# A change to a kernel

A Trainium2 kernel in Tile. Each change is traced through the code before it is run; then its result is given, and at the end why.

## The inputs

The reference program's inputs, by name, type and shape:

~~~text
x: float32 [12500, 64]
src: int32 [212500]
dst: int32 [212500]
edge_attr_8: float32 [212500, 8]
edge_type_16: int32 [212500]
L0_gnn_weight: float32 [16, 64, 64]
L1_gnn_W1: float32 [136, 64]
L1_gnn_b1: float32 [64]
L1_gnn_W2: float32 [64, 64]
L1_gnn_b2: float32 [64]
~~~

## The kernel

This version passes the check below. Parts that the changes do not touch are left out, as marked.

~~~python
from contextlib import ExitStack, contextmanager
import numpy as np
import concourse.bacc as bacc
import concourse.bass as bass
import concourse.tile as tile
from concourse import mybir
from concourse._compat import with_exitstack
from concourse.bass_utils import run_bass_kernel_spmd
from concourse.masks import make_identity, make_upper_triangular
F32 = mybir.dt.float32
BF16 = mybir.dt.bfloat16
I32 = mybir.dt.int32
# ... lines 13 to 15 left out
ENG = mybir.EngineType
PSUM = bass.MemoryType.PSUM
DRAM = bass.MemoryType.DRAM
P = 128
N = 12500
D = 64
R = 16
EA = 8
E = 212500
EPS = 1e-5
NB = -(-N // P)
# ... lines 27 to 32 left out
NT = 1664
EP = NT * P
PAD_DST = N
DA = D + 1
G = 4
W = 40
WT = 12
RW = R * WT
# ... lines 41 to 51 left out
PARTS = EP // (P * ROW)
UPTO = [0, 188, 384, 580, 776, 972, 1168, 1364, 2 * -(-NTC // 2)]
PMAX = max(b - a for a, b in zip(UPTO, UPTO[1:]))
EC = EP - N + P * 8 // 5 + 7
# ... lines 56 to 58 left out
LPARTS = EP // (P * LROW)
# ... lines 60 to 65 left out
def turns(lag, n, early=lambda g: 0):
    most, least = lag
    of = {}
    for g in range(n):
        of.setdefault(max(early(g), g + max(least, min(most, most - (g - (n - 40)) // 4))), []).append(g)
    return of
NW = NB * P + W
BS = 2
GS2 = 17
SLACK = 2
SN = BS * P
NFIN = NB // BS + 1
BLOCKS = [(BS * k, BS) for k in range(NFIN - 2)] + [(NB - 2, 1), (NB - 1, 1)]
NREG = NFIN - 3
FIN = [-(-GS2 * (k + 1) // 2) + SLACK - 1 for k in range(NREG)] + [408, 412, NGR - 1]
STEP = [sum(f < g for f in FIN) for g in range(NGR)]
FIN1 = [8 * (k + 1) + SLACK - 1 for k in range(NREG)] + [384, 388, NGC - 1]
STEP1 = [sum(f < g for f in FIN1) for g in range(NGC)]
def bounds():
    least, most = [(0, 0)], [(0, 0)]
    for k in range(NFIN - 1):
        b0, nb = BLOCKS[k]
        end = (b0 + nb) * P
        x = (FIN1[k] + 1) * G * P
        least.append((x + end, end))
        ahead = end + AHEAD - WT
        if x + ahead < E:
            most.append((x + ahead, ahead))
        x = (FIN[k] + 1) * G * P
        least.append((x, end))
        most.append((min(x, E) - 1, end + AHEAD2 - W))
    for c in range(1, PARTS):
        most.append((c * P * ROW, c * P * ROW - UPTO[c] * P))
    for q in range(1, LPARTS):
# ... lines 100 to 108 stand in the diff
NG = NT // P
SB = 8
NS = -(-((EP + NB * (P - 1)) // P) // SB) * SB
NSB = NS // SB
CH = 17
assert NSB % CH == 0
JT = -(-NS // P)
REC = 4 + EA
def bc(ap, axis, n, shape):
    return ap.unsqueeze(axis).to_broadcast(shape)
@with_exitstack
def gnn_kernel(
    ctx: ExitStack, tc, x, src, dst, etype, attr, src_t, dst_t, attr_t, rows_c, rows_l, first, last, step_t, step_c, least, most, w_rel, w1, b1, w2, b2, out
):
    nc = tc.nc
    V, S, G_, T = nc.vector, nc.scalar, nc.gpsimd, nc.tensor
    keep = ctx.enter_context(tc.tile_pool(name="keep", bufs=1))
# ... lines 126 to 133 stand in the diff
    ident = keep.tile([P, P], F32, name="ident")
    make_identity(nc, ident)
    iota_n = keep.tile([P, P], F32, name="iota_n")
    G_.iota(iota_n, pattern=[[1, P]], base=0, channel_multiplier=0, allow_small_or_imprecise_dtypes=True)
    eps = keep.tile([P, 1], F32, name="eps")
    V.memset(eps, EPS)
    x_sb = keep.tile([P, NB * D], F32, name="x_sb")
# ... lines 141 to 145 left out
        if b0 + LB == NB:
            V.memset(x3[:, NB - 1, :], 0.0)
            Q.dma_start(x3[:tail, NB - 1, :], x[(NB - 1) * P :])
    flag = keep.tile([1, 1], I32, name="flag")
    NCK = 3 * PARTS + 4 * LPARTS + 3
    odds = keep.tile([P, NCK], F32, name="odds")
    V.memset(odds, 0.0)
# ... lines 153 to 167 stand in the diff
        rs = pool.tile([P, 2, nb], F32, name=f"{name}_rs")
        for k in range(nb):
            V.bn_stats(st[:, k, :], x_b[:, k, :])
        for k in range(nb):
            V.bn_aggr(mv[:, k, :], st[:, k, :])
        S.activation(rs[:, 0, :], mv[:, :, 1], AF.Sqrt, bias=eps, scale=1.0)
        V.reciprocal(rs[:, 1, :], rs[:, 0, :])
        return mv, rs[:, 1, :]
    def layer_norm(pool, b0, nb, name):
# ... lines 177 to 179 left out
        V.tensor_tensor(h, x3[:, b0 : b0 + nb, :], bc(mv[:, :, 0], 2, D, shape), op=ALU.subtract)
        V.scalar_tensor_tensor(h, h, 0.0, bc(rs, 2, D, shape), op0=ALU.max, op1=ALU.mult)
        return h
    def load_front(pool):
# ... lines 184 to 187 left out
        for k, nb in enumerate(FRONT):
# ... lines 189 to 195 left out
    def front(pool, xf):
        for k, nb in enumerate(FRONT):
# ... lines 198 to 200 left out
            off = pool.tile([P, nb], F32, name="r_off")
            last = V.scalar_tensor_tensor(off, mv[:, :, 0], -1.0, rs, op0=ALU.mult, op1=ALU.mult)
            on_s = nb * 4 // 5 if nb >= LB // 2 else nb
            for k in range(on_s):
                S.activation(x_b[:, k, :], x_b[:, k, :], AF.Relu, bias=off[:, k : k + 1], scale=rs[:, k : k + 1])
            if on_s < nb:
                v = slice(on_s, nb)
                shape = [P, nb - on_s, D]
                V.tensor_tensor(x_b[:, v, :], x_b[:, v, :], bc(mv[:, v, 0], 2, D, shape), op=ALU.subtract)
                V.scalar_tensor_tensor(x_b[:, v, :], x_b[:, v, :], 0.0, bc(rs[:, v], 2, D, shape), op0=ALU.max, op1=ALU.mult)
            nc.sync.dma_start(h_rows.rearrange("(p j) c -> p j c", p=P)[:, j0 : j0 + nb, :], x_b)
            yield last
    def in_order():
        with ExitStack() as c2:
            own = c2.enter_context(tc.tile_pool(name="own", bufs=1))
            land = c2.enter_context(tc.tile_pool(name="land", bufs=14))
            c3 = c2.enter_context(ExitStack())
            prep = c3.enter_context(tc.tile_pool(name="prep", bufs=2))
# ... lines 219 to 234 left out
            V_, S_, T_, Q_, P_ = (InOrder(e) for e in (V, S, T, nc.sync, G_))
# ... lines 236 to 240 left out
            def first_of(rows, Q):
                d = prep.tile([P // 2, 2], I32, name="r_first")
                Q.dma_start(d, rows[:, 0, :1].rearrange("(h p) o -> p (h o)", h=2))
# ... lines 244 to 248 left out
            tables = [own.tile([P, RH, SN + AHEAD], F32, name=f"table{k}") for k in range(2)]
            src_c = own.tile([P, UPTO[-1]], I32, name="src_c")
            rsel = own.tile([P, RH], F32, name="rsel")
            G_.iota(rsel, pattern=[[2, RH]], base=0, channel_multiplier=0, allow_small_or_imprecise_dtypes=True)
            V.tensor_single_scalar(rsel[D:], rsel[D:], 1.0, op=ALU.add)
            place_c = own.tile([P // 2, PARTS, 2], F32, name="place_c")
# ... lines 255 to 261 left out
            none = own.tile([1, NB * P - N], F32, name="none")
            G_.memset(none, -1.0)
            G_.dma_start(t_loop[N:, :].rearrange("n o -> o n"), none)
            wrel = own.tile([P, RH, D], F32, name="wrel")
            for k in range(2):
                G_.dma_start(wrel[k * D : (k + 1) * D], w_rel[k::2].rearrange("r i o -> i r o"))
            local = own.tile([P, NT], F32, name="local")
            sums = [own.tile([DA, SN + AHEAD2], F32, name=f"sums{k}") for k in range(2)]
            first_row = own.tile([1, NGR], I32, name="first_row")
            G_.dma_start(first_row, first.unsqueeze(0))
            src_i = own.tile([P, NT], I32, name="src_i")
            place_row = own.tile([1, NGR], I32, name="place_row")
            G_.dma_start(place_row, step_t[::G].unsqueeze(0))
            w1ab = own.tile([P, 2, D], F32, name="w1ab")
            for k in range(2):
                G_.dma_start(w1ab[k * D : (k + 1) * D], w1[: 2 * D].rearrange("(k i) o -> i k o", k=2))
            b1_bc = own.tile([P, D], F32, name="b1_bc")
            G_.dma_start(b1_bc, b1.unsqueeze(0).to_broadcast([P, D]))
# ... lines 280 to 310 stand in the diff
                f = prep.tile([n, RB], I32, name="local_f", bufs=1)
                o = prep.tile([n, RB, G * P], BF16, name="local_o", bufs=1)
                Q_.dma_start(d, dst[:EP].rearrange("(n g e) -> n g e", n=n, g=RB))
                Q_.dma_start(f, first.rearrange("(n g) -> n g", n=n))
                yield from rest(8)
                for g in range(RB):
                    V_.tensor_tensor(o[:, g, :], d[:, g, :], f[:, g : g + 1].to_broadcast([n, G * P]), op=ALU.subtract)
                    yield
                Q_.dma_start(dst_l.rearrange("(n g) e -> n g e", n=n), o)
                Q_.dma_start(src_i, src_t)
                for t in sums:
                    V_.memset(t, 0.0)
                V_.tensor_scalar(first_row, first_row, 0.0, float(N), op0=ALU.max, op1=ALU.min)
                V_.tensor_tensor(place_row, first_row, place_row, op=ALU.subtract)
                yield
                V_.tensor_scalar(place_row, place_row, 0.0, float(SN + AHEAD2 - W), op0=ALU.max, op1=ALU.min)
                yield
            def locals_of(c):
                n = NT // NCH
                cs = slice(c * n, (c + 1) * n)
                d = prep.tile([P, n], I32, name="local_e", bufs=1)
                f = prep.tile([P, n // G], I32, name="local_w", bufs=1)
                Q_.dma_start(d, dst_t[:, cs])
                Q_.dma_start(f, first[c * n // G : (c + 1) * n // G].unsqueeze(0).to_broadcast([P, n // G]))
                yield from rest(8)
                V_.tensor_tensor(
                    local[:, cs].rearrange("p (g k) -> p g k", k=G),
                    d.rearrange("p (g k) -> p g k", k=G),
# ... lines 339 to 363 stand in the diff
                few = prep.tile([P, 1], F32, name="c_few")
                rows, firsts = rows
                at = prep.tile([P // 2, 2], F32, name="c_at")
                to = prep.tile([P // 2, 2], I32, name="c_to")
                f = prep.tile([P, 3, WIN + 1], F32, name="c_f", bufs=1)
                v = prep.tile([P, WIN], I32, name="c_v", bufs=1)
                move = prep.tile([P, WIN], I32, name="c_move", bufs=1)
                w = prep.tile([P, CL, 2], I32, name="c_out")
                dst_w, src_w, typ_w = rows[:, 0, :], rows[:, 1, :WIN], rows[:, 2, :WIN]
                past, m, word = f[:, 0, :], f[:, 1, :WIN], f[:, 2, :WIN]
                V.tensor_copy(d0, dst_w[:, :1])
                V.tensor_scalar(past, dst_w, d0, None, op0=ALU.subtract)
                yield
                V.tensor_tensor(m, past[:, 1:], past[:, :WIN], op=ALU.is_equal)
                V.tensor_tensor(m, m, past[:, :WIN], op=ALU.mult)
                yield
                V.tensor_scalar(word, typ_w, 1.0, 0.0, op0=ALU.add, op1=ALU.max)
                V.tensor_scalar(word, word, float(R + 1), float(SRC), op0=ALU.min, op1=ALU.mult)
                yield
                V.tensor_tensor(word, word, src_w, op=ALU.add)
                V.scalar_tensor_tensor(v, m, float(MOVE), word, op0=ALU.mult, op1=ALU.add)
                yield
                V.tensor_single_scalar(next(odds_of), past[:, WIN - 1 : WIN], float(WIN - 1 - CL), op=ALU.is_gt)
                V.tensor_single_scalar(few, past[:, ROW : ROW + 1], float(ROW - CL), op=ALU.is_lt)
                V.scalar_tensor_tensor(
                    next(odds_of), dst_w[:, ROW : ROW + 1], float(N), few, op0=ALU.is_lt, op1=ALU.mult
                )
                V.tensor_tensor(at, place_c[:, c, :], firsts, op=ALU.subtract)
                V.tensor_scalar(at, at, 0.0, float(EC - CL), op0=ALU.max, op1=ALU.min)
                V.tensor_single_scalar(to, at, 2.0, op=ALU.mult)
# ... lines 394 to 403 left out
                yield from rest(8)
                yield from store(edges_c, to, w.rearrange("p c k -> p (c k)"), rest)
            def store(table, to, rows, rest, pause=16):
                for half in range(2):
                    P_.indirect_dma_start(
                        out=table[:, :],
                        out_offset=bass.IndirectOffsetOnAxis(ap=to[:, half : half + 1], axis=0),
                        in_=rows[half * P // 2 : (half + 1) * P // 2],
                        in_offset=None,
                    )
                    yield from rest(pause)
            def load_loops(q):
                w = prep.tile([P, 3, LWIN + 1], I32, name="l_in", bufs=1)
                Q_.dma_start(w, rows_l[q])
                return w, first_of(rows_l[q], Q_)
            def loops(q, rows, pauses=(8, 16)):
                d0 = prep.tile([P, 1], F32, name="l_d0")
                few = prep.tile([P, 1], F32, name="l_few")
                rows, firsts = rows
                to = prep.tile([P // 2, 2], I32, name="l_to")
# ... lines 424 to 426 left out
                dst_w, src_w, typ_w = rows[:, 0, :], rows[:, 1, :LWIN], rows[:, 2, :LWIN]
                past, ends, key, typ = f[:, 0, :], f[:, 1, :LWIN], f[:, 2, :LWIN], f[:, 3, :LWIN]
                V_.tensor_copy(d0, dst_w[:, :1])
                V_.tensor_scalar(past, dst_w, d0, None, op0=ALU.subtract)
                yield
                V_.tensor_tensor(ends, past[:, 1:], past[:, :LWIN], op=ALU.subtract)
# ... lines 433 to 435 left out
                V_.tensor_scalar(key, past[:, :LWIN], -32.0, 32.0 * 64, op0=ALU.mult, op1=ALU.add)
                yield
                V_.scalar_tensor_tensor(key, typ, float(R + 1), key, op0=ALU.min, op1=ALU.add)
                yield
                V_.scalar_tensor_tensor(key, ends, 1.0, key, op0=ALU.is_equal, op1=ALU.mult)
                yield
                own_w = slice(0, LROW)
                V_.scalar_tensor_tensor(
                    typ[:, own_w], ends[:, own_w], -1.0, ends[:, own_w], op0=ALU.add, op1=ALU.mult, accum_out=next(odds_of)
# ... lines 445 to 480 left out
            def codes(c, q, row, psA, V, S, T, rest):
# ... lines 482 to 524 left out
                S.copy(code[:, :nt].rearrange("p (r i) -> p i r", i=2), turned[:, 1, :, :n])
# ... lines 526 to 528 left out
            def take(bank):
                while bank:
                    yield
                bank.append(1)
            def gather(table, idx, g, last):
                t = land.tile([P, G, D], F32, name="rows")
                tiles = [i for i in range(G) if g * G + i < last]
                for i in tiles:
                    k = g * G + i
                    P_.indirect_dma_start(
# ... lines 539 to 541 left out
                        in_offset=bass.IndirectOffsetOnAxis(ap=idx[:, k : k + 1], axis=0),
                    )
                return t, len(tiles)
            def relations(code, k, n):
                off = wk.tile([P, G, RW], BF16, name="off_r")
                oh = wk.tile([P, G, RW], F32, name="oh_r", bufs=L1_PE[0] + 2)
                for i in range(n):
                    S_.activation(off[:, i, :], iota_s, AF.Abs, bias=code[:, k + i : k + i + 1])
                S_.activation(oh[:, :n, :], off[:, :n, :], AF.Relu, bias=1.0, scale=-1.0)
                return oh
            def windows(row, k, top, engine, n=RG):
                with behind(engine.engine):
                    _, vals = nc.values_load_multi_w_load_instructions(
# ... lines 555 to 561 left out
            def go_on(k):
                n = BLOCKS[k][1] * P
                S_.copy(tables[(k + 1) % 2][:, :, :AHEAD], tables[k % 2][:, :, n : n + AHEAD])
            def finish(k, psA):
                t = tables[k % 2]
                b0, nb = BLOCKS[k]
                long = nb == BS
                if long:
                    yield from rest(2)
                pT = psA.tile([P, BS, D], F32, name="pT", bufs=1)
                for b in range(nb):
                    for r in range(RH):
                        T_.matmul(
# ... lines 575 to 582 left out
                yield from rest(4)
# ... lines 584 to 594 left out
                S_.activation(rs[:, 0, :], mv[:, :, 1], AF.Sqrt, bias=eps, scale=1.0)
                V_.tensor_tensor(h, x_b, bc(mv[:, :, 0], 2, D, [P, nb, D]), op=ALU.subtract)
                yield from rest(2)
                V_.reciprocal(rs[:, 1, :], rs[:, 0, :])
                V_.scalar_tensor_tensor(h, h, 0.0, bc(rs[:, 1, :], 2, D, [P, nb, D]), op0=ALU.max, op1=ALU.mult)
                yield from rest(3)
                hT_p = psA.tile([P, P], F32, name="pab", bufs=2)
                rows = nb * D
                T_.transpose(hT_p[:rows, :], h.rearrange("p k d -> p (k d)"), ident)
                yield from rest(2)
                hT = wk.tile([P, P], F32, name="hT")
# ... lines 606 to 640 stand in the diff
                n = min(b0 + 2, NB) - b0
                yield from some(tables[k % 2], AHEAD if k else 0, b0, n, psA)
            def some(t, at, b0, n, psA):
                if n <= 0:
                    return
                assert (b0 + n) * P <= LOOPS_UPTO[len(stored)]
                rows = slice(b0 * P, (b0 + n) * P)
                h = prep.tile([P, BS, D], F32, name="b_h", bufs=3)
                rel = prep.tile([P, BS * P], F32, name="b_rel", bufs=3)
                Q_.dma_start(h[:, :n], h_rows[rows, :].rearrange("(b p) d -> p b d", p=P))
                Q_.dma_start(rel[:, : n * P], t_loop[rows, :].rearrange("n o -> o n").to_broadcast([P, n * P]))
                yield from rest(12)
                yield from take(bank)
                turned = psA.tile([P, BS * P], F32, name="hT", bufs=1)
                for i in range(n):
                    for half in range(2):
                        T_.matmul(
# ... lines 658 to 663 left out
                yield from rest(2)
                for r in range(RH):
                    V_.scalar_tensor_tensor(
# ... lines 667 to 671 left out
                        op1=ALU.mult,
# ... lines 673 to 676 left out
            def verdict(psA):
# ... lines 678 to 683 left out
                Q_.dma_start(span[:, 0, :], first.rearrange("(n g) -> n g", g=G))
                Q_.dma_start(span[:, 1, :], last.rearrange("(n g) -> n g", g=G))
                Q_.dma_start(lim[:, 0, :, : len(LEAST)], least.unsqueeze(0))
                Q_.dma_start(lim[:, 1, :, : len(MOST)], most.unsqueeze(0))
                V_.memset(one, 1.0)
                yield from rest(8)
                V_.scalar_tensor_tensor(
                    bad, span[:, 1, :], -float(W), span[:, 0, :], op0=ALU.add, op1=ALU.is_ge,
                    accum_out=next(odds_of)[: NGR // G],
                )
                for k, (n, op) in enumerate(((len(LEAST), ALU.is_lt), (len(MOST), ALU.is_gt))):
                    V_.scalar_tensor_tensor(
                        bad_l[:, :n], lim[:, k, 0, :n], 0.0, lim[:, k, 1, :n], op0=ALU.add, op1=op,
                        accum_out=next(odds_of)[:1],
# ... lines 698 to 701 left out
                yield from rest(4)
                all_p = psA.tile([1, 1], F32, name="pab", bufs=2)
                T_.matmul(all_p, lhsT=one, rhs=count, start=True, stop=True)
                yield from rest(4)
                V_.tensor_copy(flag, all_p)
                yield
            def chain(*parts):
                for part in parts:
                    yield from part
            def prepare(c, psA):
                rows = load_rows(c, Q_)
                yield from rest(6)
                yield from compact(c, rows, V_, rest)
                yield from rest(16)
                q, row = load_tiles(c, Q_)
                yield from rest(10)
                yield from codes(c, q, row, psA, V_, S_, T_, rest)
            def more_loops(q):
                rows = load_loops(q)
                yield from rest(8)
                yield from loops(q, rows)
            def beside_part(c, psA):
                if c + 1 < PARTS:
                    yield from prepare(c + 1, psA)
# ... lines 726 to 728 left out
                    yield from local_targets()
                    yield from weights_of_attributes()
                yield from locals_of(c)
                if c + 1 == PARTS:
                    yield from verdict(psA)
            def first_layer(psA, loops_0):
                first_loops = loops(0, loops_0, (12, 4))
# ... lines 736 to 747 stand in the diff
                def products(g, i):
                    for half in range(2):
                        T_.matmul(
                            pa_of[g][half * D : (half + 1) * D, i, :],
                            lhsT=rows_of[g][:, i, :],
                            rhs=oh_of[g][:, i, half * HW : (half + 1) * HW],
                            start=True,
                            stop=True,
                        )
                def add(a, i):
                    k = a * G + i
                    if i < n_of[a]:
                        ca, ka = part_of(a)
                        ka += i
                        if ka % RG == 0:
                            n = min(RG, UPTO[ca + 1] - UPTO[ca] - ka)
                            at.update(enumerate(windows(codes_of[ca][1], ka, SN + AHEAD - WT, V_, n), k))
                        to = tables[STEP1[a] % 2][:, :, bass.ds(at.pop(k), WT)]
                        V_.tensor_tensor(to, to, pa_of[a][:, i, :].rearrange("p (r n) -> p r n", r=RH), op=ALU.add)
                at = {}
                for it in range(NGC + L1_ADD[1]):
                    g = it
                    if g < NGC:
                        c, kc = part_of(g)
                        if kc == 0:
# ... lines 773 to 783 stand in the diff
                    for g in of_oh.get(it, []):
                        c, kc = part_of(g)
                        oh_of[g] = relations(codes_of[c][0], kc, n_of[g])
                    if it < BEGIN:
                        for _ in range(G):
                            next(first_loops, None)
                        if it == BEGIN - 2:
                            for _ in first_loops:
                                pass
                            first_begin = [begin(0, psA), some(tables[0], SN, BS, 1, psA), begin(1, psA)]
                            for part in first_begin:
                                next(part)
                        if it == BEGIN - 1:
                            for _ in chain(*first_begin):
                                pass
                    now, adds = of_pe.get(it, []), of_add.get(it, [])
                    for g in now:
                        pa_of[g] = psA.tile([P, G, HW], F32, name="pa", bufs=4)
                    for j in range(max(len(now), len(adds))):
                        for i in range(G):
                            if j < len(now) and i < n_of[now[j]]:
                                products(now[j], i)
                            if j >= len(adds):
                                continue
                            a = adds[j]
                            add(a, i)
                            for _ in range(1 if a <= FIN1[NREG - 1] else 2 if a <= FIN1[NFIN - 2] else 3):
# ... lines 811 to 818 stand in the diff
                                pass
                            for _ in fresh:
                                next(coming, None)
                            if k + 1 < NFIN:
                                go_on(k)
                            open_step = finish(k, psA)
# ... lines 825 to 832 stand in the diff
            def results(k, ps):
                (b0, nb), t = BLOCKS[k], sums[k % 2]
                po = ps.tile([P, BS, D], F32, name="po", bufs=1)
                for i in range(nb):
                    T_.matmul(po[:, i, :], lhsT=t[:, i * P : (i + 1) * P], rhs=w2b, start=True, stop=True)
                if nb == BS:
                    yield from rest(3)
                o = wk2.tile([P, BS, D], F32, name="o", bufs=3)
# ... lines 841 to 843 left out
                if nb == BS:
                    yield
                if b0 == NB - 1:
                    S_.dma_start(out[b0 * P :], o[:tail, 0, :])
                else:
                    S_.dma_start(
# ... lines 850 to 852 left out
            def second_layer(ps):
                iota_p = ps.tile([P, W], F32, name="iota_p", bufs=1)
                V_.tensor_copy(iota_p, iota_s[:, :W])
                open_step = iter(())
                a_of, n_of, oh_of, pz_of, hid_of, pa_of = {}, {}, {}, {}, {}, {}
                at, at_b = {}, {}
                of_z, of_hid, of_pe, of_add = (turns(lag, NGR) for lag in (L2_Z, L2_HID, L2_PE, L2_ADD))
                for it in range(NGR + L2_ADD[1]):
                    g = it
                    if g < NGR:
# ... lines 863 to 901 stand in the diff
                            hid_of[g] = wk2.tile([P, G, D], F32, name="z", bufs=3)
                            V_.tensor_tensor(hid_of[g][:, :n, :], pz_of.pop(g)[:, :n, :], a_of.pop(g)[:, :n, :], op=ALU.add)
                    for g in of_hid.get(it, []):
                        n = n_of[g]
                        if n:
                            z = hid_of[g]
                            hid_of[g] = hid[g % NHID]
                            S_.activation(hid_of[g][:, :n, :D], z[:, :n, :], AF.Relu)
                            oh_of[g] = wk2.tile([P, G, W], F32, name="oh", bufs=5)
                            V_.tensor_tensor(
                                oh_of[g][:, :n, :],
                                bc(local[:, g * G : g * G + n], 2, W, [P, n, W]),
                                bc(iota_p, 1, n, [P, n, W]),
                                op=ALU.is_equal,
                            )
                    for g in of_pe.get(it, []):
                        n = n_of[g]
                        if n:
                            if g % 4 == 0:
                                pa = ps.tile([DA, 4, W], F32, name="pa", bufs=2)
                            pa_of[g] = pa[:, g % 4, :]
                            r, o = hid_of.pop(g), oh_of.pop(g)
                            for i in range(n):
                                T_.matmul(pa_of[g], lhsT=r[:, i, :], rhs=o[:, i, :], start=(i == 0), stop=(i == n - 1))
                    next(open_step, None)
                    for g in of_add.get(it, []):
                        if n_of[g]:
                            if g % RG == 0:
                                at.update(enumerate(windows(place_row, g, SN + AHEAD2 - W, V_), g))
                            to = sums[STEP[g] % 2][:, bass.ds(at.pop(g), W)]
                            V_.tensor_tensor(to, to, pa_of.pop(g), op=ALU.add)
                        if g in FIN:
                            k = FIN.index(g)
                            for _ in open_step:
                                pass
# ... lines 937 to 939 left out
                            open_step = results(k, ps)
                for _ in open_step:
                    pass
            with tc.tile_pool(name="own_ps1", bufs=1, space=PSUM) as psA:
                h_of = front(fr, xf)
                for _ in range(2):
                    next(h_of)
                for _ in compact(0, rows_0, V, lambda n: ()):
                    pass
                q, row = load_tiles(0, nc.sync)
                for _ in range(3):
                    next(h_of)
                for _ in codes(0, q, row, psA, V, S, T, lambda n: ()):
                    pass
                loops_0 = load_loops(0)
                for last_front in h_of:
                    pass
                last_ins[V] = last_front
                c4.close()
                wk = c3.enter_context(tc.tile_pool(name="first_wk", bufs=2))
                first_layer(psA, loops_0)
            c3.close()
            wk2 = c2.enter_context(tc.tile_pool(name="second_wk", bufs=2))
            last_ins.clear()
            with tc.tile_pool(name="own_ps2", bufs=1, space=PSUM) as psB:
                second_layer(psB)
    def in_any_order():
        for b0 in range(0, NB, XB):
            load_x(b0, nc.sync)
        with ExitStack() as c0:
            rel_rows = dram.tile([NB * P, R * D], F32, name="rel_rows")
            rel_table = rel_rows.rearrange("n (r d) -> (n r) d", r=R)
            recs = dram.tile([P * NS, REC], I32, name="recs")
            blk_dram = dram.tile([2, P * JT], I32, name="blk_dram")
# ... lines 974 to 976 left out
            with ExitStack() as c1:
                big = c1.enter_context(tc.tile_pool(name="p1big", bufs=1))
                wk = c1.enter_context(tc.tile_pool(name="p1wk", bufs=2))
# ... lines 980 to 1072 left out
                def relation_products(b):
# ... lines 1074 to 1090 left out
                    rows = wk.tile([P, R * D], F32, name="rows", bufs=3)
# ... lines 1092 to 1100 left out
                        at = wk.tile([P, CB * OB, EA], F32, name="at")
# ... lines 1102 to 1184 left out
            def block_offsets(sb, k, engine):
                w = (D, DA)[k]
                _, vals = nc.values_load_multi_w_load_instructions(
# ... lines 1188 to 1194 left out
            with ExitStack() as c2:
                wk = c2.enter_context(tc.tile_pool(name="p2wk", bufs=2))
                ps = c2.enter_context(tc.tile_pool(name="p2ps", bufs=3, space=PSUM))
                for sb in range(NSB):
# ... lines 1199 to 1207 left out
                    for i in range(SB):
                        to = x_sb[:, bass.ds(at_x[i], D)]
                        V.tensor_tensor(to, to, pa[:, i, :], op=ALU.add)
            late = c0.enter_context(tc.tile_pool(name="late", bufs=1))
# ... lines 1212 to 1216 left out
            w1c = late.tile([SB * EA, SB, D], F32, name="w1c")
# ... lines 1218 to 1220 left out
            b1_bc = late.tile([P, D], F32, name="b1_bc")
# ... lines 1222 to 1225 left out
            with ExitStack() as c3:
                wk = c3.enter_context(tc.tile_pool(name="p3wk", bufs=2))
                ps = c3.enter_context(tc.tile_pool(name="p3ps", bufs=2, space=PSUM))
                LB = 14
                for b0 in range(0, NB, LB):
                    h = layer_norm(wk, b0, LB, "s")
                    a_st = wk.tile([P, LB, D], F32, name="a_st")
                    for b in range(0, LB, 2):
# ... lines 1234 to 1238 left out
                        pab = ps.tile([P, 2, 2, D], F32, name="pab")
# ... lines 1240 to 1255 left out
            with ExitStack() as c4:
                wk = c4.enter_context(tc.tile_pool(name="p4wk", bufs=2))
                ps1 = c4.enter_context(tc.tile_pool(name="p4ps1", bufs=1, space=PSUM))
                ps = c4.enter_context(tc.tile_pool(name="p4ps", bufs=2, space=PSUM))
# ... lines 1260 to 1262 left out
                for sb in range(NSB):
# ... lines 1264 to 1274 left out
                    ohT = wk.tile([P, SB, P], F32, name="ohT")
# ... lines 1276 to 1280 left out
                    at_b = block_offsets(sb, 0, ENG.PE)
# ... lines 1282 to 1290 left out
                    for q in range(2):
# ... lines 1292 to 1294 left out
                        for i in range(4):
                            to = agg[:, bass.ds(at_g[q * 4 + i], DA)]
                            V.tensor_tensor(to, to, pg[:, i, :], op=ALU.add)
            with ExitStack() as c5:
                wk = c5.enter_context(tc.tile_pool(name="p5wk", bufs=3))
                ps = c5.enter_context(tc.tile_pool(name="p5ps", bufs=2, space=PSUM))
# ... lines 1301 to 1322 left out
def kernel(x, src, dst, edge_attr_8, edge_type_16, L0_gnn_weight, L1_gnn_W1, L1_gnn_b1, L1_gnn_W2, L1_gnn_b2):
# ... lines 1324 to 1331 left out
    src_p, typ_p, attr_p = padded(src, 0, len(dst_p)), padded(edge_type_16, -1, len(dst_p)), padded(edge_attr_8, 0)
    def rows(parts, row, width):
        order = np.arange(parts * P).reshape(parts, P // 2, 2).transpose(0, 2, 1).reshape(-1)
        at = order[:, None] * row + np.arange(width + 1)
# ... lines 1336 to 1339 left out
        at, limit = np.array(of, np.int32).T
# ... lines 1341 to 1378 left out
~~~

## The check

Each version is built for the chip and then run in the instruction-level simulator with its race detector on. The run must end, and the outputs must be finite and agree with the reference within bounds. A version can fail by a data race, a semaphore race, a deadlock, NaN or inf, wrong values, a read of memory that it has not written, or a refusal by the build. The simulator fills memory that was never written with NaN and refuses most reads of bytes that still belong to an earlier tile. Tile gives a tile its slot at its first write; tiles of one tag take their slots in the order in which the code first writes them, while other ready work may be reordered; a deadlock over slots is found when the kernel is built. The race detector takes semaphore waits and drains, with what follows from them, as order. Queue order serves between TensorE's matmuls and transposes, except in the row-tile case below; on another engine it does not order a compute instruction's write after an earlier compute instruction's read, whatever the distance. It also counts as data races, when nothing orders them, two engines on one PSUM bank and 32-partition quadrant, reads included; two matmuls from different row tiles of one tiling mode into one bank and quadrant; and two Pool instructions in which different Q7 cores both read or both write the same 16 partitions, the cores being counted from each operand's start partition. A wait on an engine's compute instruction covers its earlier compute instructions. Most reads of SBUF or PSUM bytes last written under another tensor's name are refused, padding included.

## Change 1, to the kernel above

~~~diff
--- before.py
+++ after.py
@@ -100,9 +100,8 @@
         least.append((q * P * LROW, LOOPS_UPTO[q]))
     return least, most
 LEAST, MOST = bounds()
-W3 = 3 * W
-A9 = 9 * EA
-ACH = 512
+WE = W + EA
+NBW = 10
 RG = 8
 RB = 4
 NCH = 8
@@ -126,8 +125,7 @@
     dram = ctx.enter_context(tc.tile_pool(name="dram", bufs=1, space=DRAM))
     h_rows = dram.tile([NB * P, D], F32, name="h_rows")
     a_rows = dram.tile([NB * P, D], F32, name="a_rows")
-    b_rows = dram.tile([NW, 3 * D], BF16, name="b_rows")
-    attr_p = dram.tile([3, EA, EP], BF16, name="attr_p")
+    b_rows = dram.tile([NW, D], F32, name="b_rows")
     dst_l = dram.tile([NGR, G * P], BF16, name="dst_l")
     edges_c = dram.tile([EC * 2, 1], I32, name="edges_c")
     t_loop = dram.tile([NB * P, 1], F32, name="t_loop")
@@ -153,15 +151,8 @@
     odds_of = iter([odds[:, k : k + 1] for k in range(NCK)])
     iota_s = keep.tile([P, RW], F32, name="iota_s")
     G_.iota(iota_s, pattern=[[1, RW]], base=0, channel_multiplier=0, allow_small_or_imprecise_dtypes=True)
-    neg_w = keep.tile([W3, 1], F32, name="neg_w")
+    neg_w = keep.tile([W, 1], F32, name="neg_w")
     G_.iota(neg_w, pattern=[[0, 1]], base=0, channel_multiplier=-1, allow_small_or_imprecise_dtypes=True)
-    for k in (2, 1):
-        part_k = keep.tile([W3, 1], F32, name=f"part{k}")
-        V.tensor_scalar(part_k, neg_w, -float(k * W), float(W), op0=ALU.is_le, op1=ALU.mult)
-        if k == 2:
-            part_2 = part_k
-    V.tensor_tensor(part_k, part_k, part_2, op=ALU.add)
-    V.tensor_tensor(neg_w, neg_w, part_k, op=ALU.add)
     def stats(pool, x_b, nb, name):
         st = pool.tile([P, nb, 6], F32, name=f"{name}_st")
         mv = pool.tile([P, nb, 2], F32, name=f"{name}_mv")
@@ -280,31 +271,21 @@
             w2b = own.tile([DA, D], F32, name="w2b")
             G_.dma_start(w2b[:D, :], w2)
             G_.dma_start(w2b[D:DA, :], b2.unsqueeze(0))
-            w1c = own.tile([EA, D], F32, name="w1c")
-            w1c_p = own.tile([EA, 3, D], BF16, name="w1c_p")
-            w1c_9 = own.tile([A9, D], BF16, name="w1c_9")
+            b_win = [own.tile([WE, D], F32, name=f"b_win{k}") for k in range(NBW)]
             NHID = 6
             hid = [own.tile([P, G, DA], F32, name=f"hid{k}") for k in range(NHID)]
             for t in hid:
                 G_.memset(t[:, :, D:], 1.0)
-            zero = own.tile([W, 3 * D], BF16, name="zero")
+            zero = own.tile([W, D], F32, name="zero")
             G_.memset(zero, 0.0)
             G_.dma_start(b_rows[NB * P :, :], zero)
             def rest(n):
                 for _ in range(n):
                     yield
             def weights_of_attributes():
-                Q_.dma_start(w1c, w1[2 * D :])
-                yield from rest(8)
-                for j in range(3):
-                    S_.copy(w1c_p[:, j, :], w1c)
+                for t in b_win:
+                    Q_.dma_start(t[W:, :], w1[2 * D :])
                     yield
-                    if j < 2:
-                        V_.tensor_tensor(w1c, w1c, w1c_p[:, j, :], op=ALU.subtract)
-                    for k in range(3):
-                        r = (3 * j + k) * EA
-                        Q_.dma_start(w1c_9[r : r + EA, :], w1c_p[:, j, :])
-                        yield
             def local_targets():
                 n = NGR // RB
                 d = prep.tile([n, RB, G * P], I32, name="local_d", bufs=1)
@@ -339,25 +320,6 @@
                     bc(f, 2, G, [P, n // G, G]),
                     op=ALU.subtract,
                 )
-                yield
-            def attributes(c):
-                k = P // EA
-                cols = lambda t: t.rearrange("i (k e) -> i k e", k=k)[:, :, c * ACH : (c + 1) * ACH]
-                a = wk.tile([P, ACH], F32, name="attr_a")
-                rest = wk.tile([P, ACH], F32, name="attr_r")
-                parts = wk.tile([P, 3, ACH], BF16, name="attr_p")
-                Q_.dma_start(a, cols(attr_t))
-                for _ in range(4):
-                    yield
-                S_.copy(parts[:, 0, :], a)
-                yield
-                V_.tensor_tensor(rest, a, parts[:, 0, :], op=ALU.subtract)
-                yield
-                S_.copy(parts[:, 1, :], rest)
-                yield
-                V_.tensor_tensor(parts[:, 2, :], rest, parts[:, 1, :], op=ALU.subtract)
-                for j in range(3):
-                    Q_.dma_start(cols(attr_p[j]), parts[:, j, :])
                 yield
             def compact(c, rows, V, rest):
                 d0 = prep.tile([P, 1], F32, name="c_d0")
@@ -606,35 +568,22 @@
                 S_.copy(hT[:rows, :], hT_p[:rows, :])
                 yield from rest(2)
                 ab = wk.tile([P, 2, BS, D], F32, name="ab")
-                bp = wk.tile([P, BS, 3, D], BF16, name="bp")
-                pabs = []
+                pab = psA.tile([P, BS, 2, D], F32, name="pab", bufs=2)
                 for i in range(nb):
-                    pab = psA.tile([P, 2, D], F32, name="pab", bufs=2)
                     T_.matmul(
-                        pab.rearrange("p s d -> p (s d)"),
+                        pab[:, i].rearrange("p s d -> p (s d)"),
                         lhsT=hT[i * D : (i + 1) * D, :],
                         rhs=w1ab[i * D : (i + 1) * D].rearrange("i k o -> i (k o)"),
                         start=True,
                         stop=True,
                     )
-                    pabs.append(pab)
                 yield from rest(3)
-                for i, pab in enumerate(pabs):
-                    S_.copy(ab[:, 0, i, :], pab[:, 0, :])
-                    V_.tensor_tensor(ab[:, 1, i, :], pab[:, 1, :], b1_bc, op=ALU.add)
+                S_.copy(ab[:, 0, :nb, :], pab[:, :nb, 0, :])
+                V_.tensor_tensor(ab[:, 1, :nb, :], pab[:, :nb, 1, :], bc(b1_bc, 1, nb, [P, nb, D]), op=ALU.add)
                 rows = slice(b0 * P, (b0 + nb) * P)
-                Q_.dma_start(a_rows[rows, :].rearrange("(b p) d -> p b d", p=P), ab[:, 0, :nb, :])
-                yield
-                b_f, bp = ab[:, 1, :nb, :], bp[:, :nb]
-                S_.copy(bp[:, :, 0, :], b_f)
-                V_.tensor_tensor(b_f, b_f, bp[:, :, 0, :], op=ALU.subtract)
-                yield
-                S_.copy(bp[:, :, 1, :], b_f)
-                V_.tensor_tensor(bp[:, :, 2, :], b_f, bp[:, :, 1, :], op=ALU.subtract)
-                yield
-                Q_.dma_start(
-                    b_rows[rows, :].rearrange("(b p) c -> p b c", p=P), bp.rearrange("p b k d -> p b (k d)")
-                )
+                for k, to in enumerate((a_rows, b_rows)):
+                    Q_.dma_start(to[rows, :].rearrange("(b p) d -> p b d", p=P), ab[:, k, :nb, :])
+                yield
             codes_of = {}
             def begin(k, psA):
                 b0 = BLOCKS[k][0] + (1 if k else 0)
@@ -736,12 +685,11 @@
                 for _ in range(16):
                     next(first_loops)
                 first_begin = []
-                open_step, beside, coming, fresh = iter(()), iter(()), iter(()), iter(())
+                open_step, coming, fresh = iter(()), iter(()), iter(())
                 n_of, oh_of, rows_of, pa_of = {}, {}, {}, {}
                 of_pe = turns(L1_PE, NGC, lambda g: BEGIN + 1 + g // 2)
                 of_add = turns(L1_ADD, NGC, lambda g: BEGIN + 2 + g // 2)
                 of_oh = turns((0, 0), NGC, lambda g: BEGIN + g // 2 if g < 2 * BEGIN else 0)
-                chunk = 0
                 def part_of(g):
                     c = sum(g * G >= b for b in UPTO[1:])
                     return c, g * G - UPTO[c]
@@ -773,11 +721,6 @@
                             for _ in coming:
                                 next(fresh, None)
                             coming = beside_part(c, psA)
-                        if g % 12 == 6 and chunk < EP // (P // EA) // ACH:
-                            for _ in beside:
-                                pass
-                            beside = attributes(chunk)
-                            chunk += 1
                         if g % 56 == 16 and g // 56 < NB // LB:
                             load_x(g // 56 * LB, Q_)
                         rows_of[g], n_of[g] = gather(h_rows[:, :], src_c, g, NTC)
@@ -811,8 +754,6 @@
                                 next(open_step, None)
                             next(fresh, None)
                             next(coming, None)
-                            if i % 2:
-                                next(beside, None)
                         if j < len(adds) and adds[j] in FIN1:
                             k = FIN1.index(adds[j])
                             for _ in open_step:
@@ -825,8 +766,6 @@
                             if k + 2 < NFIN:
                                 fresh = chain(rest(14), begin(k + 2, psA))
                 for _ in coming:
-                    pass
-                for _ in beside:
                     pass
                 for _ in open_step:
                     pass
@@ -863,39 +802,28 @@
                         if g % RG == 0:
                             at_b.update(enumerate(windows(first_row, g, PAD_DST, Q_), g))
                         if g % RB == 0:
-                            local_bc = wk2.tile([W3, RB * G * P], BF16, name="local_bc", bufs=3)
+                            local_bc = wk2.tile([W, RB * G * P], BF16, name="local_bc", bufs=3)
                             Q_.dma_start(
                                 local_bc,
-                                dst_l[g : g + RB, :].rearrange("g e -> (g e)").unsqueeze(0).to_broadcast([W3, RB * G * P]),
+                                dst_l[g : g + RB, :].rearrange("g e -> (g e)").unsqueeze(0).to_broadcast([W, RB * G * P]),
                             )
+                            of_edges = wk2.tile([WE, RB * G * P], F32, name="of_edges", bufs=3)
+                            Q_.dma_start(of_edges[W:, :], attr_t[:, g * G * P : (g + RB) * G * P])
                         a_of[g], n_of[g] = gather(a_rows[:, :], src_i, g, NTR)
                         n = n_of[g]
                         if n:
-                            bw = wk2.tile([W3, D], BF16, name="bw", bufs=10)
-                            Q_.dma_start(
-                                bw, b_rows[bass.ds(at_b.pop(g), W), :].rearrange("n (k d) -> k n d", k=3)
-                            )
-                            at9 = wk2.tile([A9, G * P], BF16, name="at9", bufs=10)
-                            Q_.dma_start(
-                                at9,
-                                attr_p[:, :, g * G * P : (g + 1) * G * P]
-                                .rearrange("k i e -> (k i) e")
-                                .unsqueeze(0)
-                                .to_broadcast([3, 3 * EA, G * P]),
-                            )
-                            off = wk2.tile([W3, G * P], BF16, name="off")
-                            ohT = wk2.tile([W3, G * P], BF16, name="ohT", bufs=6)
-                            S_.activation(
-                                off, local_bc[:, (g % RB) * G * P : (g % RB + 1) * G * P], AF.Abs, bias=neg_w
-                            )
-                            S_.activation(ohT, off, AF.Relu, bias=1.0, scale=-1.0)
+                            bw = b_win[g % NBW]
+                            Q_.dma_start(bw[:W, :], b_rows[bass.ds(at_b.pop(g), W), :])
                             if g % 2 == 0:
+                                cols = slice(g % RB * G * P, (g % RB + 2) * G * P)
+                                off = wk2.tile([W, 2 * G * P], BF16, name="off")
+                                S_.activation(off, local_bc[:, cols], AF.Abs, bias=neg_w)
+                                S_.activation(of_edges[:W, cols], off, AF.Relu, bias=1.0, scale=-1.0)
                                 pz = ps.tile([P, 2, G, D], F32, name="pz", bufs=4)
                             pz_of[g] = pz[:, g % 2]
                             for i in range(n):
-                                cols = slice(i * P, (i + 1) * P)
-                                T_.matmul(pz_of[g][:, i, :], lhsT=ohT[:, cols], rhs=bw, start=True, stop=False)
-                                T_.matmul(pz_of[g][:, i, :], lhsT=at9[:, cols], rhs=w1c_9, start=False, stop=True)
+                                k = (g % RB * G + i) * P
+                                T_.matmul(pz_of[g][:, i, :], lhsT=of_edges[:, k : k + P], rhs=bw, start=True, stop=True)
                     for g in of_z.get(it, []):
                         n = n_of[g]
                         if n:
~~~

### Trace

1. The hunks, in order.
- Constants: `W3`, `A9`, `ACH` go; `WE = W + EA` = 48, `NBW = 10` come.
- DRAM: `b_rows` becomes `[NW, D]` F32; `attr_p` goes.
- `neg_w` shrinks to `[W, 1]`; the `part{k}` corrections go.
- `w1c`, `w1c_p`, `w1c_9` go; ten tiles `b_win{k}` `[48, 64]` F32 in `own`; `zero` becomes `[40, 64]` F32; `weights_of_attributes` loads `t[W:, :]`.
- `attributes(c)` goes, with tags `attr_a`, `attr_r`, `attr_p`.
- `finish`: one PSUM tile `pab` `[P, BS, 2, D]` (tag `pab`, `bufs=2`) for both blocks; one ScalarE copy, one VectorE add, two stores; `bp` goes.
- `first_layer`: `beside` and `chunk` go, in four hunks.
- `second_layer`: `local_bc` on 40 partitions; new `of_edges` `[48, 2048]` F32, `bufs=3`; `bw` is `b_win[g % NBW]`; `off` covers two groups; one fp32 matmul per tile into `pz`.

2. Does the new `pab` build? Per partition it holds 2 × 2 × 64 × 4 = 1024 bytes, padded to one 2 KiB bank. The tag is shared with `hT_p` (512 bytes) and `all_p`, each one bank, so the tag still takes two banks. Each output `pab[:, i]` is 128 contiguous fp32 columns, bytes 0 to 511 for i = 0 and 512 to 1023 for i = 1, inside the bank. Slots: `hT_p` takes one and `pab` the other, where the earlier code needed three allocations per call. No slot cycle arises here.

3. Which row tiles write that bank? For a long block (`nb == BS`, k = 0 up to `NFIN - 3` = 47, with NB = 98 and NFIN = 50):
- i = 0: `lhsT=hT[0:64, :]`, `rhs=w1ab[0:64]`, K = 64, operands start at partition 0.
- i = 1: `lhsT=hT[64:128, :]`, `rhs=w1ab[64:128]`, K = 64, operands start at partition 64.

The Trainium skill, page "TensorE: Matmul & The Clock Gate", states that the row position of a tile follows the partition at which `lhsT` and `rhs` start. So i = 0 runs in row tile 0 and i = 1 in row tile 64, both of the same 64-row, 128-column tiling mode. Both outputs cover partitions 0 to 127, all four quadrants, and by step 2 both lie in one bank.

4. Is anything ordering the two matmuls? They are adjacent on TensorE with no `yield` between them. The second reads `hT` and `w1ab`, which the first does not write, and it writes columns disjoint from the first's. The removed line `pab = psA.tile([P, 2, D], F32, name="pab", bufs=2)` stood inside `for i in range(nb)`, so each row tile had its own live tile and hence its own bank; that separation goes with the line. The wrapper `InOrder` is defined in lines left out; the printed lines show no semaphore wait or drain between the two. Tile gives two TensorE instructions on one bank queue order only, and the check does not accept queue order across row tiles. The Trainium skill, page "PSUM — Partial Sum Buffer", says different row tiles cannot use one bank at once and that software must synchronise them. The pair is a PSUM bank conflict, met at `finish(0)`, opened at a = `FIN1[0]` = 8 + 2 − 1 = 9, and again in every long block. The last two blocks have `nb` = 1 and are free of it.

5. Do the written-bits spoil the values? The second `start=True` clears the bits of the whole bank, not the data, and `pab[:, 0]` is a finished single matmul. Nothing accumulates afterwards, so the values stand.

6. The readers of `pab`: `S_.copy` of `pab[:, :nb, 0, :]` and `V_.tensor_tensor` of `pab[:, :nb, 1, :]` are two engines on one bank of one tensor, which Tile serialises. The add has one PSUM input and one SBUF input, `b1_bc` broadcast to `[128, nb, 64]`, which is legal. The stores read `ab[:, k, :nb, :]`, all of it written, F32 to F32, with no cast on the Sync queue.

7. Does an earlier event precede step 4? `products` puts half 0 and half 1 on partitions 0 to 63 and 64 to 127, disjoint quadrants, and is unchanged. `neg_w` is `iota` with multiplier −1 over 40 partitions: values 0 to −39, which is what the `Abs` needs. `G_.dma_start(b_rows[NB * P :, :], zero)` copies 40 × 64 F32 into rows 12544 to 12583; `NW` = 12584, shapes agree. Removing `beside` removes only the producers of `attr_p`, whose sole printed reader `at9` is also removed.

8. Are `b_win` bytes written before the read? Rows 40 to 47 come from `w1[128:]`, read earlier into `w1c` of shape `[8, 64]`, so the shape fits; the target at partition 40 is a DMA destination. The call sits in `beside_part` under a condition in lines left out. Rows 0 to 39 come from `Q_.dma_start(bw[:W, :], ...)` per group: g = 0 uses `b_win0`, g = 9 `b_win9`, g = 10 `b_win0` again, and that load follows the matmuls of g = 0 in program order on the same tile, a write after read that Tile tracks. The offset is clamped to `N` = 12500, and 12500 + 40 ≤ 12584.

9. `of_edges` by hand, NGR = 1664 / 4 = 416. g = 0: new tile, DMA into rows 40 to 47, all 2048 columns; `cols` = 0:1024, rows 0 to 39 written; matmuls at k = 0, 128, 256, 384. g = 1: k = 512 to 896, inside 0:1024. g = 2: `cols` = 1024:2048. g = 3: k = 1536 to 1920. Last batch g = 412: `attr_t` columns 210944 to 212992 = `EP`. E / 128 gives 1661 tiles if `NTR` is that count, whose line is left out; then g = 414 has n = 4 and writes the columns that g = 415 reads at k = 1536. Every read is covered, and the activations start at partition 0.

10. Second-layer matmuls: K = 48, both operands F32 from partition 0, one row tile; `pz` is 2 × 4 × 64 × 4 = 2048 bytes, one bank, each write single with `start=True`. The sum over rows 0 to 39 selects the `b_rows` row and rows 40 to 47 add attributes times `w1[128:]`, the same terms as before.

11. SBUF. `own` gains 10 × 256 bytes and loses about 1 KiB. `second_wk` gains 3 × 8192 for `of_edges` and 2048 for `off`, and loses 10240 (`at9`), 6144 (`ohT`) and 1280 (`bw`): about 9 KiB more, opened after `c3.close()`. The first layer loses 14 KiB of `attr` tags. The total cannot be formed from the printed lines.

12. Weighing. A refusal for space would come first but no printed line shows it. The conflict of steps 3 and 4 is present on every schedule and is met in the first `finish`, ahead of all second-layer code, where no fault was found. The forecast is a data race: two matmuls from row tiles 0 and 64 into the single bank of `pab`.

Verdict before the run: it fails with a data race (chance of passing: 7 in 100).

### Result

The version failed with a data race.

~~~text
PsumBankConflict: PSUM bank conflict (core 0): PE WRITE(pab_1622) and the earlier PE WRITE(pab_1622) both use PSUM bank 7, partitions 0-31, and nothing orders them: the earlier instruction is PE instruction #186 and engine PE is only synchronized with PE instructions through #177. PSUM collision: two Tensor Engine matmuls from different row tiles (stationary operands at SBUF partitions 0 and 64, tiling mode 64x128) write the same PSUM bank quadrant (partitions 0-127 and 0-127) without ordering. The PE array runs different row tiles of one tiling mode concurrently; on trn2 this is NRT error 1004 (PSUM_COLLISION) at 4 or more fp32 columns per matmul and silently wrong sums at 1-2 columns.
Prior Instruction I-1623 :  PE Matmult wait:S[Activation_49]>=198 out=[dt.float32@pab_1622_set:[[256, 128], [1, 128]]] in=[dt.float32@w1ab_142_set:[[128, 64], [1, 128]], dt.float32@hT_1575_set:[[128, 64], [1, 128]]] start_tensor_calc=True stop_tensor_calc=True tile_size=(64, 128) tile_position=(0, 0) 
Current Instruction I-1624 :  PE Matmult out=[dt.float32@pab_1622_set+128:[[256, 128], [1, 128]]] in=[dt.float32@w1ab_142_set+8192:[[128, 64], [1, 128]], dt.float32@hT_1575_set+8192:[[128, 64], [1, 128]]] start_tensor_calc=True stop_tensor_calc=True tile_size=(64, 128) tile_position=(64, 0)  update:S[PE_49]+=4
~~~

## Trying a fix

Steps 3 and 4 found this fault: I-1623 at tile_position (0, 0) and I-1624 at (64, 0) both write pab_1622, PSUM bank 7, unordered. One repair is separate live banks, so `pab` returns inside `for i in range(nb)`; its readers then go per block.

~~~diff
--- before.py
+++ after.py
@@ -569,8 +569,10 @@
                 yield from rest(2)
                 ab = wk.tile([P, 2, BS, D], F32, name="ab")
-                pab = psA.tile([P, BS, 2, D], F32, name="pab", bufs=2)
+                pabs = []
                 for i in range(nb):
+                    pab = psA.tile([P, 2, D], F32, name="pab", bufs=2)
+                    pabs.append(pab)
                     T_.matmul(
-                        pab[:, i].rearrange("p s d -> p (s d)"),
+                        pab.rearrange("p s d -> p (s d)"),
                         lhsT=hT[i * D : (i + 1) * D, :],
                         rhs=w1ab[i * D : (i + 1) * D].rearrange("i k o -> i (k o)"),
@@ -579,6 +581,7 @@
                     )
                 yield from rest(3)
-                S_.copy(ab[:, 0, :nb, :], pab[:, :nb, 0, :])
-                V_.tensor_tensor(ab[:, 1, :nb, :], pab[:, :nb, 1, :], bc(b1_bc, 1, nb, [P, nb, D]), op=ALU.add)
+                for i, pab in enumerate(pabs):
+                    S_.copy(ab[:, 0, i, :], pab[:, 0, :])
+                    V_.tensor_tensor(ab[:, 1, i, :], pab[:, 1, :], b1_bc, op=ALU.add)
                 rows = slice(b0 * P, (b0 + nb) * P)
                 for k, to in enumerate((a_rows, b_rows)):
~~~

Each row tile again has its own live PSUM tile, and two live tiles never share a bank. Tag `pab` keeps two banks: the second tile takes the slot of `hT_p`, already copied into `hT`, as in the passing kernel. What remains is untested second-layer code: the `b_win` reloads and the two-part fill of `of_edges`. Steps 8 to 11 found no fault there, so a pass is more likely than not. Chance of passing: 85 in 100.

The patched version passed the check.

The run confirms that one live `pab` per row tile removes the conflict, and that the rest of change 1 passes in the simulator alongside it; nothing was run on a chip. The patch cures the fault. It gives up the shared PSUM tile of `finish` and the single copy and single add that read it; the joint store loop and the other hunks stay, none tested alone. No other printed place needs mending.

## Why change 1 failed

The deciding rule is in the message and in the Trainium skill, page "PSUM — Partial Sum Buffer": different row tiles must not write one bank and quadrant at once, and software has to separate them. Before the change, a `pab` allocated per `i`, padded to its own bank, did so. A chip would be harmed: at 128 fp32 columns, above the threshold of 4, an overlap raises error 1004 (not run on a chip).

The trace in hindsight. Steps 3 and 4 decided it.

Left-out lines carried step 4 (`InOrder`, though the second matmul shows no wait), step 8 (the condition on the call of `weights_of_attributes`), step 9 (`NTR`) and step 11 (the SBUF total). The failing version built, which settles space. The patched version differs from it only in `finish`, so `b_win` and `of_edges` pass in the simulator. The message does not name the block; `finish(0)` is likely.

To carry over. When a change merges per-iteration PSUM tiles into one tile, compare the start partitions of each matmul's `lhsT` and `rhs`: matmuls from different row tiles of one tiling mode into the same quadrants need separate banks, or a semaphore wait or an explicit drain between them, even with disjoint columns.
